# A change to a kernel

A Trainium2 kernel in raw Bass. Each change is traced through the code before it is run; then its result is given, and at the end why.

## The inputs

From the reference program:

~~~python
kernel_name = 'mk_macaron_d1_jaxref_r8_382a0a'
~~~

The reference program's inputs, by name, type and shape:

~~~text
L0_attn_x: float32 [1, 1024, 256]
L0_attn_Wq: float32 [256, 256]
L0_attn_Wk: float32 [256, 64]
L0_attn_Wv: float32 [256, 64]
L0_attn_Wo: float32 [256, 256]
L0_attn_bo: float32 [256]
L0_ffn_router_weight: float32 [8, 256]
L0_ffn_e_score_correction_bias: float32 [8]
L0_ffn_gate_w: float32 [8, 176, 256]
L0_ffn_up_w: float32 [8, 176, 256]
L0_ffn_down_w: float32 [8, 256, 176]
L0_ffn_shared_gate_w: float32 [352, 256]
L0_ffn_shared_up_w: float32 [352, 256]
L0_ffn_shared_down_w: float32 [256, 352]
~~~

## The kernel

This version passes the check below. Parts that the changes do not touch are left out, as marked.

~~~python
from contextlib import ExitStack
import concourse.bass as bass
from concourse import mybir
F32 = mybir.dt.float32
F32R = mybir.dt.float32r
BF16 = mybir.dt.bfloat16
I32 = mybir.dt.int32
ALU = mybir.AluOpType
ACT = mybir.ActivationFunctionType
AX_X = mybir.AxisListType.X
P = 128
T = 1024
TT = T // P
H = 256
HC = H // P
E = 8
NG = 4
I_MOE = 176
I_SHARED = 352
SH_BLOCKS = -(-I_SHARED // P)
RT_BLOCKS = E * I_MOE // P
BLOCKS = SH_BLOCKS + RT_BLOCKS
HALF = 512
STEPS = 2 * BLOCKS
WARM = 18
LAST = BLOCKS - 2
GU = 4 * P
WB = GU + H
SCALE = 2.5
EPS = 1e-5
HEADS = 16
KV = 4
QG = HEADS // KV
D = 16
UNITS = TT * KV
QK_SCALE = 0.25
NEG = -1e30
GR = 2 * D
C_WQ = 0
C_WK = C_WQ + HC * QG * P
C_WV = C_WK + HC * P
C_WO = C_WV + HC * KV * D
C_RW = C_WO + QG * H
C_END = C_RW + HC * E
def macaron_kernel(nc, x_in, w_blocks, w_small, row_kind, router_bias, out_bias, out):
    with ExitStack() as ctx:
        def sb(name, shape, dt=F32, stack=ctx):
            return stack.enter_context(nc.sbuf_tensor(name, shape, dt))
        def sem(name):
            return ctx.enter_context(nc.semaphore(name))
        psum = ctx.enter_context(nc.psum_tensor("psum", [P, 8, 512], F32))
        bank = [psum[:, i, :] for i in range(8)]
        x = sb("x", [P, TT, H])
        xh = sb("xh", [P, HC, T], F32R)
        xl = sb("xl", [P, HC, T], F32R)
        wraw = sb("wraw", [P, BLOCKS, WB])
        wh = sb("wh", [P, 2, WB], F32R)
        wl = sb("wl", [P, 2, WB], F32R)
        ah = sb("ah", [P, C_RW], F32R)
        al = sb("al", [P, C_RW], F32R)
        rw = sb("rw", [P, HC, 2, E], F32R)
        ident = sb("ident", [P, P])
        zeros = sb("zeros", [P, 512], BF16)
        negs = sb("negs", [P, 2 * P], BF16)
        sel_q = sb("sel_q", [P, 2, P])
        vprev = sb("vprev", [P, 2, KV * (P + GR)], F32R)
        vdiff = sb("vdiff", [P, 2, KV * (P + GR)], F32R)
        kinds = sb("kinds", [P, 2])
        rbias = sb("rbias", [P, E])
        obias = sb("obias", [P, H])
        bst = sb("bst", [P, TT, 6])
        mv = sb("mv", [P, TT, 2])
        ve = sb("ve", [P, TT])
        lnv = sb("lnv", [P, TT])
        rs = sb("rs", [P, TT])
        nt = sb("nt", [P, 2, TT])
        r8 = sb("r8", [P, 8, TT * E])
        r4 = sb("r4", [P, 4, TT * NG])
        r16 = sb("r16", [P, 2, TT * NG * NG])
        tie4 = sb("tie4", [P, NG, NG])
        tie8 = sb("tie8", [P, E, E])
        cwt = sb("cwt", [TT * E, P])
        with ExitStack() as ffn_stack:
            cwb = sb("cwb", [P, RT_BLOCKS + 1, T], F32, ffn_stack)
            act_h = sb("act_h", [P, 4, HALF], F32, ffn_stack)
            hh = sb("hh", [P, 4, HALF], F32R, ffn_stack)
            hl = sb("hl", [P, 4, HALF], F32R, ffn_stack)
        with ExitStack() as attn_stack:
            vf = sb("vf", [P, TT + 1, KV, D], F32, attn_stack)
            vd = sb("vd", [P, TT, KV, D], F32, attn_stack)
            vc = sb("vc", [P, TT + 1, KV, GR], F32R, attn_stack)
            vdc = sb("vdc", [P, TT, KV, GR], F32R, attn_stack)
            kh = sb("kh", [P, T], F32R, attn_stack)
            kl = sb("kl", [P, T], F32R, attn_stack)
            qs = sb("qs", [P, QG, T], F32R, attn_stack)
            qh = sb("qh", [P, 2, HALF], F32R, attn_stack)
            qb = sb("qb", [P, 2, HALF], F32, attn_stack)
            qring = sb("qring", [P, 2, 2, QG * P], F32R, attn_stack)
            kring = sb("kring", [P, 2, 2, 2 * P], F32R, attn_stack)
            nmax = sb("nmax", [P, 2, QG], F32, attn_stack)
            prob = sb("prob", [P, 2, QG * P], F32, attn_stack)
            pall = sb("pall", [P, 2, 2, QG * P], F32R, attn_stack)
            pcur = sb("pcur", [P, 2, 2, QG * P], F32R, attn_stack)
            idle_p = sb("idle_p", [P, 4], F32, attn_stack)
            idle = sb("idle", [P, 4], F32, attn_stack)
            psums = sb("psums", [P, 2, KV, QG], F32, attn_stack)
            rsums = sb("rsums", [P, KV, QG], F32, attn_stack)
            rexp = sb("rexp", [P, QG, KV, GR], F32, attn_stack)
            rden = sb("rden", [P, QG * P], F32, attn_stack)
            att = sb("att", [P, QG * P], F32, attn_stack)
            oh = sb("oh", [P, QG * P], F32R, attn_stack)
            ol = sb("ol", [P, QG * P], F32R, attn_stack)
        wsm = cwb[:, RT_BLOCKS - 2:RT_BLOCKS + 1, :].rearrange("p a b -> p (a b)")
        xn = act_h[:, :, :].rearrange("p a (b n) -> p (a b) n", n=H)
        cw_dram = nc.dram_tensor("cw_dram", (TT * E, P), F32, kind="Internal").ap()
        s_x = [sem(f"s_x{k}") for k in range(2)]
        s_w = [sem(f"s_w{k}") for k in range(3)]
        s_small = sem("s_small")
        s_router = sem("s_router")
        s_rh = sem("s_rh")
        s_rl = sem("s_rl")
        s_const = sem("s_const")
        s_pool = sem("s_pool")
        s_zeros = sem("s_zeros")
        s_ah = sem("s_ah")
        s_al = sem("s_al")
        s_dve = sem("s_dve")
        s_ve = sem("s_ve")
        s_ln = sem("s_ln")
        s_rs = sem("s_rs")
        s_xn = sem("s_xn")
        s_xt = sem("s_xt")
        s_xh = sem("s_xh")
        s_xl = sem("s_xl")
        s_lp = sem("s_lp")
        s_logit = sem("s_logit")
        s_er = sem("s_er")
        s_cw = sem("s_cw")
        s_cwt = sem("s_cwt")
        s_cwc = sem("s_cwc")
        s_cwd = sem("s_cwd")
        s_cwb = [sem(f"s_cwb{k}") for k in range(3)]
        s_ones = sem("s_ones")
        s_guh = sem("s_guh")
        s_gul = sem("s_gul")
        s_dwh = sem("s_dwh")
        s_dwl = sem("s_dwl")
        s_g = sem("s_g")
        s_u = sem("s_u")
        s_silu = sem("s_silu")
        s_cwm = sem("s_cwm")
        s_h = sem("s_h")
        s_hh = sem("s_hh")
        s_hl = sem("s_hl")
        s_down = sem("s_down")
        s_fin = sem("s_fin")
        s_xb = sem("s_xb")
        s_kp = sem("s_kp")
        s_kh = sem("s_kh")
        s_kl = sem("s_kl")
        s_vp = sem("s_vp")
        s_v = sem("s_v")
        s_qp = sem("s_qp")
        s_qh = sem("s_qh")
        s_qb = sem("s_qb")
        s_qd = sem("s_qd")
        s_qs = sem("s_qs")
        s_pads = sem("s_pads")
        s_ring = [sem(f"s_ring{k}") for k in range(2)]
        s_qk = [sem(f"s_qk{k}") for k in range(2)]
        s_sel = sem("s_sel")
        s_nm = sem("s_nm")
        s_exp = [sem(f"s_exp{k}") for k in range(2)]
        s_pt = [sem(f"s_pt{k}") for k in range(2)]
        s_pah = [sem(f"s_pah{k}") for k in range(2)]
        s_pal = [sem(f"s_pal{k}") for k in range(2)]
        s_pm = sem("s_pm")
        s_vz = sem("s_vz")
        s_vd = sem("s_vd")
        s_vch = sem("s_vch")
        s_vcl = sem("s_vcl")
        s_vr = [sem(f"s_vr{k}") for k in range(2)]
        s_av = sem("s_av")
        s_rd = sem("s_rd")
        s_rexp = sem("s_rexp")
        s_rt = sem("s_rt")
        s_rden = sem("s_rden")
        s_att = sem("s_att")
        s_oh = sem("s_oh")
        s_ol = sem("s_ol")
        s_wo = sem("s_wo")
        s_x2 = sem("s_x2")
        s_out = sem("s_out")
        PAIRS = TT // 2
        block = ctx.enter_context(nc.Block())
        def small_part(k):
            return slice(k * C_RW // 3, (k + 1) * C_RW // 3)
        def block_cols(b, a, z):
            if isinstance(b, int):
                return wraw[:, b, a:z]
            return wraw[:, bass.ds(b, 1), a:z].rearrange("p a n -> p (a n)")
        def diagonal(v, k):
            return v[:, k, :].rearrange("p (g n) -> p g n", g=KV)[:, :, 0:GR]
        def expert_runs(b):
            at, runs = 0, []
            while at < P:
                e = (b * P + at) // I_MOE
                n = min(P - at, (e + 1) * I_MOE - b * P - at)
                runs.append((at, n, e))
                at += n
            return runs
        def stage_of(b):
            return (b > 0) + (b > 4)
        N_CWB = [sum(len(expert_runs(b)) for b in range(RT_BLOCKS) if stage_of(b) == k) for k in range(3)]
        @block.sync
        def _(sp):
            x_tiles = x_in.rearrange("a (t p) h -> p (a t) h", p=P)
            sp.dma_start(x[:, 0:4, :], x_tiles[:, 0:4, :]).then_inc(s_x[0], 16)
            sp.dma_start(wraw[:, 0, :], w_blocks[:, 0, :]).then_inc(s_w[0], 16)
            sp.dma_start(x[:, 4:8, :], x_tiles[:, 4:8, :]).then_inc(s_x[1], 16)
            sp.dma_start(wraw[:, 1, :], w_blocks[:, 1, :]).then_inc(s_w[1], 16)
            sp.dma_start(wsm[:, C_RW:C_END], w_small[:, C_RW:C_END]).then_inc(s_router, 16)
            sp.dma_start(kinds[:], row_kind).then_inc(s_const, 16)
            sp.dma_start(rbias[:], router_bias.partition_broadcast(P)).then_inc(s_const, 16)
            sp.dma_start(obias[:], out_bias.partition_broadcast(P)).then_inc(s_const, 16)
            sp.dma_start(wsm[:, 0:C_RW], w_small[:, 0:C_RW]).then_inc(s_small, 16)
            for b in range(2, BLOCKS, 3):
                sp.dma_start(wraw[:, b:b + 3, :], w_blocks[:, b:b + 3, :]).then_inc(s_w[2], 16)
            def combine_weights(f):
                sp.wait_ge(s_cwc, f + 1)
                sp.dma_start(cw_dram, cwt[:]).then_inc(s_cwd, 16)
                sp.wait_ge(s_cwd, 16 * (f + 1))
                rows = cw_dram.rearrange("(e t) p -> e (t p)", e=E)
                for b in range(RT_BLOCKS):
                    if f == 0 and b == RT_BLOCKS - 3:
                        sp.wait_ge(s_al, 3)
                    for at, n, e in expert_runs(b):
                        sp.dma_start(cwb[at:at + n, b + 1, :], rows[e, :].partition_broadcast(n)).then_inc(s_cwb[stage_of(b)], 16)
            def to_places(i, k, first=False):
                if not first:
                    sp.wait_ge(s_qs, 2 * QG)
                    sp.wait_ge(s_kl, 2)
                    sp.wait_ge(s_qk[1], 4 * i - 4)
                alone = isinstance(i, int) and i == 0
                a = P if alone else 0
                w = slice(0, P) if alone else bass.ds(i * P - P, 2 * P)
                for d in range(2):
                    for c in range(2):
                        for g in range(2):
                            at = 2 * GR * g + GR * d
                            fr = 2 * GR * c + GR * g
                            sp.dma_start(qring[at:at + GR, k, c, :].rearrange("p (h q) -> p h q", h=QG).bitcast(F32),
                                         qs[fr:fr + GR, :, bass.ds(i * P, P)].bitcast(F32)).then_inc(s_ring[k], 16)
                            sp.dma_start(kring[at:at + GR, k, c, a:2 * P].bitcast(F32),
                                         (kh, kl)[d][fr:fr + GR, w].bitcast(F32)).then_inc(s_ring[k], 16)
                if not first:
                    sp.wait_ge(s_vcl, 4)
                    sp.wait_ge(s_av, 4 * i - 4)
                for dst, src in ((vprev, vc), (vdiff, vdc)):
                    v = src[:, bass.ds(i, 1), :, :].rearrange("p a g w -> p (a g) w")
                    sp.dma_start(diagonal(dst, k).bitcast(F32), v.bitcast(F32)).then_inc(s_vr[k], 16)
            combine_weights(0)
            sp.wait_ge(s_qs, QG)
            sp.wait_ge(s_kl, 1)
            sp.wait_ge(s_vcl, 2)
            to_places(0, 0, True)
            to_places(1, 1, True)
            with sp.Fori(1, TT // 2) as j:
                for k in range(2):
                    to_places(2 * j + k, k)
            combine_weights(1)
            out_tiles = out.rearrange("a (t p) h -> p (a t) h", p=P)
            for b in range(PAIRS):
                sp.wait_ge(s_fin, PAIRS + b + 1)
                sp.dma_start(out_tiles[:, 2 * b:2 * b + 2, :], x[:, 2 * b:2 * b + 2, :]).then_inc(s_out, 16)
            sp.wait_ge(s_out, 16 * PAIRS)
        @block.gpsimd
        def _(pool):
            pool.memset(ident[:], 0.0).then_inc(s_pool, 1)
            pool.memset(zeros[:], 0.0).then_inc(s_zeros, 1)
            pool.memset(negs[:, 0:P], 1.0 / (2 * GR))
            pool.memset(negs[:, P:2 * P], NEG)
            pool.memset(tie4[:], 1.0).then_inc(s_pool, 1)
            pool.memset(tie8[:], 1.0).then_inc(s_pool, 1)
            pool.wait_ge(s_pool, 3)
            pool.affine_select(out=ident[:], in_=ident[:], compare_op=ALU.not_equal, fill=1.0, base=0,
                               pattern=[[-1, P]], channel_multiplier=1).then_inc(s_pool, 1)
            pool.affine_select(out=tie4[:], in_=tie4[:], compare_op=ALU.is_gt, fill=0.0, base=0,
                               pattern=[[1, NG], [-1, NG]], channel_multiplier=0).then_inc(s_pool, 1)
            pool.affine_select(out=tie8[:], in_=tie8[:], compare_op=ALU.is_gt, fill=0.0, base=0,
                               pattern=[[1, E], [-1, E]], channel_multiplier=0).then_inc(s_pool, 1)
            pool.memset(sel_q[:], 1.0)
            pool.memset(vprev[:].bitcast(F32), 0.0)
            pool.memset(vdiff[:].bitcast(F32), 0.0).then_inc(s_pads, 1)
            pool.wait_ge(s_pads, 1)
            pool.affine_select(out=sel_q[:], in_=sel_q[:], compare_op=ALU.is_ge, fill=0.0, base=0,
                               pattern=[[0, 2], [-1, P]], channel_multiplier=1).then_inc(s_pads, 1)
            def low_gate_up(b, r, n):
                pool.wait_ge(s_guh, n)
                pool.tensor_tensor(wl[:, r, 0:GU], block_cols(b, 0, GU), wh[:, r, 0:GU].bitcast(F32),
                                   ALU.subtract).then_inc(s_gul, 1)
            def low_down(b, r, n):
                pool.wait_ge(s_dwh, n)
                pool.tensor_tensor(wl[:, r, GU:WB], block_cols(b, GU, WB), wh[:, r, GU:WB].bitcast(F32),
                                   ALU.subtract).then_inc(s_dwl, 1)
            def first_low_parts(f):
                for b in range(2):
                    low_gate_up(b, b, BLOCKS * f + b + 1)
                    low_down(b, b, BLOCKS * f + b + 1)
            def low_parts(f):
                n = BLOCKS * f + 1
                low_gate_up(2, 0, n + 2)
                with pool.Fori(1, LAST // 2) as j:
                    for k in range(2):
                        low_gate_up(2 * j + k + 1, 1 - k, n + 2 * j + k + 1)
                        low_down(2 * j + k, k, n + 2 * j + k)
                low_gate_up(LAST + 1, 1, n + LAST + 1)
                low_down(LAST, 0, n + LAST)
                low_down(LAST + 1, 1, n + LAST + 1)
            pool.memset(cwb[:, 0, :], 1.0).then_inc(s_ones, 1)
            first_low_parts(0)
            pool.wait_ge(s_rh, 1)
            pool.tensor_tensor(rw[:, :, 1, :], wsm[:, C_RW:C_END].rearrange("p (c e) -> p c e", c=HC),
                               rw[:, :, 0, :].bitcast(F32), ALU.subtract).then_inc(s_rl, 1)
            for k in range(3):
                pool.wait_ge(s_ah, k + 1)
                w = small_part(k)
                pool.tensor_tensor(al[:, w], wsm[:, w], ah[:, w].bitcast(F32), ALU.subtract).then_inc(s_al, 1)
            low_parts(0)
            pool.memset(vf[:, 0, :, :], 0.0)
            pool.memset(vc[:, 0, :, :].bitcast(F32), 0.0).then_inc(s_vz, 1)
            pool.wait_ge(s_vz, 1)
            for h in range(2):
                a, z = h * TT // 2, (h + 1) * TT // 2
                pool.wait_ge(s_v, h + 1)
                pool.tensor_tensor(vd[:, a:z], vf[:, a + 1:z + 1, :, :], vf[:, a:z, :, :], ALU.subtract).then_inc(s_vd, 1)
                pool.wait_ge(s_vch, 2 * h + 1)
                pool.tensor_tensor(vc[:, a + 1:z + 1, :, D:GR], vf[:, a + 1:z + 1, :, :],
                                   vc[:, a + 1:z + 1, :, 0:D].bitcast(F32), ALU.subtract).then_inc(s_vcl, 1)
                pool.wait_ge(s_vch, 2 * h + 2)
                pool.tensor_tensor(vdc[:, a:z, :, D:GR], vd[:, a:z], vdc[:, a:z, :, 0:D].bitcast(F32),
                                   ALU.subtract).then_inc(s_vcl, 1)
            first_low_parts(1)
            pool.wait_ge(s_const, 48)
            def own_tile(j, k, first=False):
                u, s = 8 * j + k, k % 2
                if not (first and k < 2):
                    pool.wait_ge(s_av, u - 1)
                for w, there in ((0, s_pah[1]), (1, s_pal[1])):
                    pool.wait_ge(there, u + 1)
                    pool.tensor_tensor(idle_p[:, 2 * s + w:2 * s + w + 1], kinds[:, 0:1], kinds[:, 1:2], ALU.add)
                    pool.affine_select(out=pcur[:, s, w, :].rearrange("p (h q) -> p h q", h=QG),
                                       in_=pall[:, s, w, :].rearrange("p (h q) -> p h q", h=QG),
                                       compare_op=ALU.is_ge, fill=0.0, base=0,
                                       pattern=[[0, QG], [1, P]], channel_multiplier=-1).then_inc(s_pm, 1)
            def heads_low(i):
                pool.wait_ge(s_oh, i + 1)
                if not (isinstance(i, int) and i == 0):
                    pool.wait_ge(s_wo, i)
                pool.tensor_tensor(ol[:], att[:], oh[:].bitcast(F32), ALU.subtract).then_inc(s_ol, 1)
                xs = x[:, i, :] if isinstance(i, int) else x[:, bass.ds(i, 1), :].rearrange("p a n -> p (a n)")
                pool.tensor_tensor(xs, xs, obias[:], ALU.add).then_inc(s_xb, 1)
            def unit_pair(j, first=False):
                for k in range(8):
                    if k == 6:
                        heads_low(2 * j)
                    if k == 2 and not first:
                        heads_low(2 * j - 1)
                    own_tile(j, k, first)
            unit_pair(0, True)
            with pool.Fori(1, TT // 2) as j:
                unit_pair(j)
# ... lines 373 to 375 left out
        def _(act):
            def inv_std(p, h):
                ts = slice(h * TT // 2, (h + 1) * TT // 2)
                act.wait_ge(s_ve, 2 * p + h + 1)
                act.activation(lnv[:, ts], ve[:, ts], ACT.Ln).then_inc(s_ln, 1)
                act.wait_ge(s_ln, 4 * p + 2 * h + 1)
                act.activation(rs[:, ts], lnv[:, ts], ACT.Exp, scale=-0.5).then_inc(s_ln, 1)
            def highs(p, h):
                for b in (2 * h, 2 * h + 1):
                    act.wait_ge(s_xt, PAIRS * p + b + 1)
                    act.activation(xh[:, :, 2 * P * b:2 * P * (b + 1)],
                                   bank[b].rearrange("p (c n) -> p c n", c=HC), ACT.Copy).then_inc(s_xh, 1)
            def high_gate_up(b, r, last):
                if last is not None:
                    act.wait_ge(s_u, last + 1)
                act.activation(wh[:, r, 0:GU], block_cols(b, 0, GU), ACT.Copy).then_inc(s_guh, 1)
            def high_down(b, r, last):
                if last is not None:
                    act.wait_ge(s_down, last + 1)
                act.activation(wh[:, r, GU:WB], block_cols(b, GU, WB), ACT.Copy).then_inc(s_dwh, 1)
# ... lines 396 to 420 left out
            def first_blocks(f, b):
                if f == 0:
                    act.wait_ge(s_w[b], 16)
                high_gate_up(b, b, STEPS * f - 2 + b if f else None)
                high_down(b, b, STEPS * f - 2 + b if f else None)
            def ffn(f):
                def split_small(k):
                    if f == 0:
                        act.activation(ah[:, small_part(k)], wsm[:, small_part(k)], ACT.Copy).then_inc(s_ah, 1)
                half_step(f, 0, 0, first=True)
                if f == 0:
                    act.wait_ge(s_small, 16)
                split_small(0)
                half_step(f, 0, 1, first=True)
                split_small(1)
                act.wait_ge(s_logit, f + 1)
                act.activation(r8[:, 0, :], r8[:, 1, :], ACT.Exp, scale=-1.0).then_inc(s_er, 1)
                half_step(f, 0, 2, first=True)
                split_small(2)
                if f == 0:
                    act.wait_ge(s_w[2], 16 * 4)
                half_step(f, 0, 3, first=True)
                half_step(f, 1, 0)
                act.wait_ge(s_cwt, f + 1)
# ... lines 445 to 450 left out
                for k in range(4):
                    half_step(f, LAST // 2, k, last=True)
            act.preload_act_table_set("natural_log_exp_and_others")
            for h in range(2):
# ... lines 455 to 461 left out
            for h in range(2):
# ... lines 463 to 466 left out
                act.wait_ge(s_kp, h + 1)
                act.activation(kh[:, HALF * h:HALF * (h + 1)], bank[4], ACT.Copy).then_inc(s_kh, 1)
                for g in range(QG):
                    n = QG * h + g
                    act.wait_ge(s_qp, n + 1)
                    if n >= 2:
                        act.wait_ge(s_qs, n - 1)
                    act.activation(qh[:, n % 2, :], bank[5 + g % 2], ACT.Copy, scale=QK_SCALE).then_inc(s_qh, 1)
                    if g % 2 == 0:
                        act.activation(qb[:, 0, :], bank[5], ACT.Copy, scale=kinds[:, 0:1]).then_inc(s_qb, 1)
                    if n == 1:
                        highs(1, 1)
# ... lines 479 to 486 left out
            def unit(j, k, first=False):
# ... lines 488 to 495 left out
                for h in range(QG):
                    lo = (h % 2) * 2 * P
                    if h % 2 == 0:
                        act.wait_ge(s_nm, 2 * u + h // 2 + 1)
                    i = act.activation(prob[:, s, h * P:(h + 1) * P], bank[2 * s + h // 2][:, lo:lo + P],
                                       ACT.Exp, bias=nmax[:, s, h:h + 1], accum_out=psums[:, k // 4, k % 4, h:h + 1])
                    if h % 2:
                        i.then_inc(s_exp[h // 2], 1)
                if k in (1, 5) and not (first and k == 1):
                    inverse_sums(2 * j + (-1 if k == 1 else 0))
                if k in (2, 6) and not (first and k == 2):
                    heads_high(2 * j + (-1 if k == 2 else 0))
            def probs_high(u, s, first):
                for b in range(2):
                    act.wait_ge(s_pt[b], u + 1)
                    if not first and b == 0:
                        act.wait_ge(s_av, u - 1)
                    act.activation(pall[:, s, 0, 2 * P * b:2 * P * (b + 1)], bank[4 + 3 * b][:, 0:2 * P], ACT.Copy)\
                       .then_inc(s_pah[b], 1)
            def inverse_sums(i):
                act.wait_ge(s_rt, i + 1)
                if not (isinstance(i, int) and i == 0):
                    act.wait_ge(s_att, i)
                act.activation(rden[:], bank[5], ACT.Copy).then_inc(s_rden, 1)
            def heads_high(i):
                act.wait_ge(s_att, i + 1)
                if not (isinstance(i, int) and i == 0):
                    act.wait_ge(s_wo, i)
                act.activation(oh[:], att[:], ACT.Copy).then_inc(s_oh, 1)
            for k in range(8):
                unit(0, k, True)
            with act.Fori(1, TT // 2) as j:
                for k in range(8):
# ... lines 529 to 537 left out
        def _(pe):
            def prep(p, h):
                if p == 0:
                    pe.wait_ge(s_pool, 6)
                for b in (2 * h, 2 * h + 1):
                    pe.wait_ge(s_xn, PAIRS * p + b + 1)
                    for c in range(HC):
                        for t in range(2):
                            at = (2 * c + t) * P
                            i = pe.transpose(bank[b][:, at:at + P], xn[:, 2 * b + t, c * P:(c + 1) * P], ident[:])
                    i.then_inc(s_xt, 1)
            def product(dst, left, right, n_left=None, first=True):
                pairs = [(0, 0), (0, 1), (1, 0)]
                chunks = len(left[0])
                for c in range(chunks):
                    for n, (a, b) in enumerate(pairs):
                        i = pe.matmul(dst, left[a][c], right[b][c], start=first and c == 0 and n == 0,
                                      stop=c == chunks - 1 and n == 2, skip_group_check=not first)
                return i
            def cols(w, at, n):
                return [w[:, at + c * n:at + (c + 1) * n] for c in range(HC)]
            def gate_up(f, j, k, t, r, first=False):
                s = STEPS * f + 4 * j + k
                if first:
                    pe.wait_ge(s_xl, PAIRS * 2 * f + 2 * t + 2)
                pe.wait_ge(s_gul, BLOCKS * f + 2 * j + r + 1)
                if not (first and k < 2):
                    pe.wait_ge(s_h, s - 1)
                for n, sm in ((0, s_g), (1, s_u)):
                    left = [[w[:, r, (2 * n + c) * P:(2 * n + c + 1) * P] for c in range(HC)] for w in (wh, wl)]
                    right = [[v[:, c, HALF * t:HALF * (t + 1)] for c in range(HC)] for v in (xh, xl)]
                    product(bank[4 + 2 * (k % 2) + n], left, right).then_inc(sm, 1)
            def down(f, j, k, t, r):
                pe.wait_ge(s_dwl, BLOCKS * f + 2 * j + r + 1)
                pe.wait_ge(s_hl, STEPS * f + 4 * j + k + 1)
                for tt in range(4):
                    tile_ = 4 * t + tt
                    dst = bank[tile_ // 2][:, (tile_ % 2) * H:(tile_ % 2 + 1) * H]
                    left = [[v[:, k, tt * P:(tt + 1) * P]] for v in (hh, hl)]
                    right = [[w[:, r, GU:WB]] for w in (wh, wl)]
                    i = product(dst, left, right, first=False)
                i.then_inc(s_down, 1)
            def open_sums(banks):
                for b in banks:
                    pe.matmul(bank[b], zeros[:, 0:P], zeros[:], start=True, stop=False, skip_group_check=True)
            def logits():
                for t in range(TT):
                    for n in range(2 * HC):
                        v, c = (xh, xl)[n // HC], n % HC
                        i = pe.matmul(bank[3][:, t * 2 * E:(t + 1) * 2 * E], v[:, c, t * P:(t + 1) * P],
                                      rw[:, c, :, :].rearrange("p a e -> p (a e)"), start=n == 0, stop=n == 2 * HC - 1)
                i.then_inc(s_lp, 1)
            def ffn(f):
                gate_up(f, 0, 0, 0, 0, True)
                prep(2 * f, 1)
                gate_up(f, 0, 1, 0, 1, True)
                if f == 0:
                    pe.wait_ge(s_rl, 1)
                pe.wait_ge(s_xl, PAIRS * (2 * f + 1))
                logits()
                open_sums((0, 1))
                down(f, 0, 0, 0, 0)
                gate_up(f, 0, 2, 1, 0, True)
                down(f, 0, 1, 0, 1)
                gate_up(f, 0, 3, 1, 1, True)
                pe.wait_ge(s_logit, f + 1)
                open_sums((2, 3))
                gate_up(f, 1, 0, 0, 0)
                down(f, 0, 2, 1, 0)
                pe.wait_ge(s_h, STEPS * f + 4)
                pe.wait_ge(s_cw, f + 1)
                pe.transpose(bank[7][0:TT * E, 0:P], r8[:, 6, :], ident[:]).then_inc(s_cwt, 1)
                pe.wait_ge(s_cwc, f + 1)
                gate_up(f, 1, 1, 1, 0)
                down(f, 0, 3, 1, 1)
                def rest_of_pair(j):
                    gate_up(f, j, 2, 0, 1)
                    down(f, j, 0, 0, 0)
                    gate_up(f, j, 3, 1, 1)
                    down(f, j, 1, 1, 0)
                with pe.Fori(1, LAST // 2 - 1) as j:
                    rest_of_pair(j)
                    gate_up(f, j + 1, 0, 0, 0)
                    down(f, j, 2, 0, 1)
                    gate_up(f, j + 1, 1, 1, 0)
                    down(f, j, 3, 1, 1)
                z = LAST // 2
                rest_of_pair(z - 1)
                gate_up(f, z, 0, 0, 0)
                down(f, z - 1, 2, 0, 1)
                gate_up(f, z, 1, 0, 1)
                down(f, z - 1, 3, 1, 1)
                gate_up(f, z, 2, 1, 0)
                down(f, z, 0, 0, 0)
                down(f, z, 1, 0, 1)
                gate_up(f, z, 3, 1, 1)
                down(f, z, 2, 1, 0)
                down(f, z, 3, 1, 1)
            parts = lambda at, n: [cols(w, at, n) for w in (ah, al)]
            xs = lambda a, z: [[v[:, c, a:z] for c in range(HC)] for v in (xh, xl)]
            pe.wait_ge(s_zeros, 1)
            for n in range(WARM):
                pe.matmul(bank[7], zeros[:, 0:P], zeros[:], start=True, stop=True)
            prep(0, 0)
            ffn(0)
            prep(1, 0)
            for h in range(2):
                pe.wait_ge(s_xl, PAIRS + 2 * h + 2)
                if h:
                    pe.wait_ge(s_kl, h)
                product(bank[4], parts(C_WK, P), xs(HALF * h, HALF * (h + 1))).then_inc(s_kp, 1)
                if h:
                    pe.wait_ge(s_v, h)
                for t in range(TT // 2):
                    at = HALF * h + t * P
                    i = product(bank[7][:, t * KV * D:(t + 1) * KV * D], xs(at, at + P), parts(C_WV, KV * D))
                i.then_inc(s_vp, 1)
                for g in range(QG):
                    n = QG * h + g
                    if n >= 2:
                        pe.wait_ge(s_qs, n - 1)
                    left = [[w[:, C_WQ + (c * QG + g) * P:C_WQ + (c * QG + g + 1) * P] for c in range(HC)] for w in (ah, al)]
                    product(bank[5 + g % 2], left, xs(HALF * h, HALF * (h + 1))).then_inc(s_qp, 1)
                    if n == 1:
                        prep(1, 1)
            def scores(j, k, first):
                u, s, g, r = 8 * j + k, k % 2, k % 4, k // 4
                if g == 0:
                    pe.wait_ge(s_ring[r], 16 * 16 * (j + 1))
                if not (first and k < 2):
                    pe.wait_ge(s_exp[1], u - 1)
                rows = slice(2 * GR * (g % 2), 2 * GR * (g % 2 + 1))
                for h in range(QG):
                    q = qring[rows, r, g // 2, h * P:(h + 1) * P]
                    lo = (h % 2) * 2 * P
                    b = bank[2 * s + h // 2]
                    if first and r == 0:
                        pe.matmul(b[:, lo:lo + P], negs[rows, 0:P], negs[rows, P:2 * P], start=True, stop=True)
                        a, z = P, 2 * P
                    else:
                        a, z = 0, 2 * P
                    i = pe.matmul(b[:, lo + a:lo + z], q, kring[rows, r, g // 2, a:z], start=True, stop=True)
                    if h % 2:
                        i.then_inc(s_qk[h // 2], 1)
            def turn(u, s, first=False):
                for b in range(2):
                    pe.wait_ge(s_exp[b], u + 1)
                    if not first:
                        pe.wait_ge(s_pal[b], u)
                    for h in range(2):
                        at = (2 * b + h) * P
                        i = pe.transpose(bank[4 + 3 * b][:, h * P:(h + 1) * P], prob[:, s, at:at + P], ident[:])
                    i.then_inc(s_pt[b], 1)
            def values(j, g, s, r, first=False):
                i = 2 * j + r
                pe.wait_ge(s_pal[1], 4 * i + g + 1)
                if g == 0:
                    pe.wait_ge(s_vr[r], 32 * (j + 1))
                    if not first:
                        pe.wait_ge(s_att, i)
                cs = slice(g * P, (g + 1) * P)
                for w in range(2):
                    o = g == 0 and w == 0
                    pe.matmul(bank[6], vprev[:, r, cs], pall[:, s, w, :], start=o, stop=False, skip_group_check=True)
                for w in range(2):
                    pe.wait_ge(s_pm, 8 * i + 2 * g + w + 1)
                    m = pe.matmul(bank[6], vdiff[:, r, cs], pcur[:, s, w, :], start=False, stop=g == KV - 1 and w == 1, skip_group_check=True)
                m.then_inc(s_av, 1)
            def turn_sums(i):
                pe.wait_ge(s_rexp, i + 1)
                if not (isinstance(i, int) and i == 0):
                    pe.wait_ge(s_x2, i)
                for h in range(QG):
                    m = pe.transpose(bank[5][:, h * P:(h + 1) * P], rexp[:, h, :, :].rearrange("p g r -> p (g r)"), ident[:])
                m.then_inc(s_rt, 1)
            def project(i):
                pe.wait_ge(s_ol, i + 1)
                left = [[v[:, h * P:(h + 1) * P] for h in range(QG)] for v in (oh, ol)]
                right = [[w[:, C_WO + h * H:C_WO + (h + 1) * H] for h in range(QG)] for w in (ah, al)]
                product(bank[5][:, 0:H], left, right).then_inc(s_wo, 1)
            def step(j, k, first=False):
                scores(j, k, first)
                if not (first and k == 0):
                    turn(8 * j + k - 1, (k + 1) % 2, first and k == 1)
                if k in (5, 1) and not (first and k == 1):
                    turn_sums(2 * j + (0 if k == 5 else -1))
                if not (first and k < 2):
                    values(j + (k - 2) // 8, (k - 2) % 4, k % 2, ((k - 2) // 4) % 2, first and k < 6)
                if k in (0, 4) and not (first):
                    project(2 * j + (-1 if k == 4 else -2))
            for k in range(8):
                if k == 1:
                    pe.wait_ge(s_kl, 2)
                    pe.wait_ge(s_qs, 2 * QG)
                step(0, k, True)
            with pe.Fori(1, TT // 2) as j:
                for k in range(8):
                    step(j, k)
            turn(UNITS - 1, 1)
            values(TT // 2 - 1, 2, 0, 1)
            project(TT - 2)
            turn_sums(TT - 1)
            values(TT // 2 - 1, 3, 1, 1)
            project(TT - 1)
            prep(2, 0)
            ffn(1)
        @block.vector
        def _(dve):
            links = [0]
            def link(i):
                links[0] += 1
                i.then_inc(s_dve, 1)
                dve.wait_ge(s_dve, links[0])
            def bn(h):
                for t in range(h * TT // 2, (h + 1) * TT // 2):
                    i = dve.bn_stats(bst[:, t, :], x[:, t, :])
                link(i)
            def variance(h):
                tiles = range(h * TT // 2, (h + 1) * TT // 2)
                ts = slice(tiles[0], tiles[-1] + 1)
                for t in tiles:
                    i = dve.bn_aggr(mv[:, t, :], bst[:, t, :])
                link(i)
                dve.tensor_scalar(ve[:, ts], mv[:, ts, 1], EPS, None, ALU.add).then_inc(s_ve, 1)
            def norm(p, h):
                tiles = range(h * TT // 2, (h + 1) * TT // 2)
                ts = slice(tiles[0], tiles[-1] + 1)
                dve.wait_ge(s_ln, 4 * p + 2 * h + 2)
                link(dve.scalar_tensor_tensor(out=nt[:, 0, ts], in0=ve[:, ts], scalar=-0.5, in1=rs[:, ts],
# ... lines 767 to 775 left out
            def lows(p, h):
                for b in (2 * h, 2 * h + 1):
                    dve.wait_ge(s_xh, PAIRS * p + b + 1)
                    cs = slice(2 * P * b, 2 * P * (b + 1))
                    dve.tensor_tensor(xl[:, :, cs], bank[b].rearrange("p (c n) -> p c n", c=HC),
                                      xh[:, :, cs].bitcast(F32), ALU.subtract).then_inc(s_xl, 1)
            def route_scores(f):
                dve.wait_ge(s_lp, f + 1)
                lg = bank[3][:, 0:2 * TT * E].rearrange("p (t a e) -> p t a e", a=2, e=E)
                link(dve.tensor_copy(v3(r8[:, 0, :], E), lg[:, :, 0, :]))
                dve.tensor_tensor(v3(r8[:, 1, :], E), lg[:, :, 1, :], v3(r8[:, 0, :], E), ALU.add).then_inc(s_logit, 1)
            def rank(vals, n, tie, above, equal, dst):
                a = vals.unsqueeze(3).to_broadcast([P, TT, n, n])
                b = vals.unsqueeze(2).to_broadcast([P, TT, n, n])
                v4 = lambda ap: ap.rearrange("p (t i j) -> p t i j", i=n, j=n)
                dve.tensor_tensor(v4(above), b, a, ALU.is_gt)
                link(dve.tensor_tensor(v4(equal), b, a, ALU.is_equal))
                q = equal.rearrange("p (t m) -> p t m", t=TT)
                link(dve.tensor_tensor(q, q, tie[:].rearrange("p i j -> p (i j)").unsqueeze(1).to_broadcast([P, TT, n * n]), ALU.mult))
                link(dve.tensor_tensor(above, above, equal, ALU.add))
                link(dve.tensor_reduce(dst, above.rearrange("p (m j) -> p m j", j=n), AX_X, ALU.add))
# ... lines 797 to 812 left out
            def route_experts(f):
                big = cwb[:, 3, :].rearrange("p (a n) -> p a n", a=2)
                rank(v3(r8[:, 4, :], E), E, tie8, big[:, 0, :], big[:, 1, :], r8[:, 5, :])
                link(dve.tensor_scalar(r8[:, 5, :], r8[:, 5, :], 2.0, None, ALU.is_lt))
                link(dve.tensor_tensor(r8[:, 5, :], r8[:, 5, :], r8[:, 2, :], ALU.mult))
                link(dve.tensor_reduce(r4[:, 3, 0:TT], v3(r8[:, 5, :], E), AX_X, ALU.add))
                link(dve.tensor_scalar(r4[:, 3, 0:TT], r4[:, 3, 0:TT], 1e-20, None, ALU.add))
                link(dve.reciprocal(r4[:, 3, TT:2 * TT], r4[:, 3, 0:TT]))
                link(dve.tensor_scalar(r4[:, 3, TT:2 * TT], r4[:, 3, TT:2 * TT], SCALE, None, ALU.mult))
                cw = r8[:, 6, :].rearrange("p (e t) -> p t e", e=E)
                dve.tensor_tensor(cw, v3(r8[:, 5, :], E), r4[:, 3, TT:2 * TT].unsqueeze(2).to_broadcast([P, TT, E]),
                                  ALU.mult).then_inc(s_cw, 1)
# ... lines 825 to 838 left out
            def finish(f, h):
                dve.wait_ge(s_down, STEPS * (f + 1) - 2 + 2 * h)
                for b in (2 * h, 2 * h + 1):
                    xs = x[:, 2 * b:2 * b + 2, :].rearrange("p t h -> p (t h)")
                    i = dve.scalar_tensor_tensor(out=xs, in0=bank[b], scalar=0.5, in1=xs, op0=ALU.mult, op1=ALU.add)
                    i.then_inc(s_fin, 1)
            def ffn(f):
                def row_of(b, t):
                    if isinstance(b, int):
                        b = max(b - SH_BLOCKS + 1, 0)
                        return cwb[:, b, HALF * t:HALF * (t + 1)]
                    return cwb[:, bass.ds(b - SH_BLOCKS + 1, 1), HALF * t:HALF * (t + 1)].rearrange("p a n -> p (a n)")
                def pair(j):
                    for k in range(4):
                        half_step(f, j, k, row_of(2 * j + k // 2, k % 2))
# ... lines 854 to 877 left out
                if f == 0:
                    dve.wait_ge(s_fin, 2)
                    bn(0)
                half_step(f, z, 3, row_of(LAST + 1, 1), (lambda: variance(0)) if f == 0 else None)
                if f == 0:
                    norm(1, 0)
# ... lines 884 to 895 left out
            def keys_low(h):
                cs = slice(HALF * h, HALF * (h + 1))
                dve.wait_ge(s_kh, h + 1)
                dve.tensor_tensor(kl[:, cs], bank[4], kh[:, cs].bitcast(F32), ALU.subtract).then_inc(s_kl, 1)
            def take_values(h):
                dve.wait_ge(s_vp, h + 1)
                dve.tensor_copy(vf[:, 1 + h * TT // 2:1 + (h + 1) * TT // 2, :, :],
                                bank[7][:, 0:TT // 2 * KV * D].rearrange("p (t g d) -> p t g d", t=TT // 2, g=KV)).then_inc(s_v, 1)
            def both_parts(h):
                for g in range(QG):
                    n = QG * h + g
                    dve.wait_ge(s_qh, n + 1)
                    if g % 2:
                        dve.tensor_scalar(qb[:, 1, :], bank[6], kinds[:, 0:1], None, ALU.mult).then_inc(s_qd, 1)
                        dve.wait_ge(s_qd, n // 2 + 1)
                    else:
                        dve.wait_ge(s_qb, n // 2 + 1)
                    dve.scalar_tensor_tensor(out=qs[:, g, HALF * h:HALF * (h + 1)],
                                             in0=qh[:, n % 2, :].bitcast(F32), scalar=kinds[:, 1:2], in1=qb[:, n % 2, :],
                                             op0=ALU.mult, op1=ALU.add).then_inc(s_qs, 1)
                    if n == 1:
# ... lines 917 to 928 left out
            def pick_max(j, k):
                u, s = 8 * j + k, k % 2
                for b in range(2):
                    v = bank[2 * s + b].rearrange("p (h w k) -> p h w k", h=2, w=2)
                    dve.wait_ge(s_qk[b], u + 1)
                    dve.memset(idle[:, 2 * s + b:2 * s + b + 1], 0.0)
                    dve.copy_predicated(v[:, :, 0, :], sel_q[:].bitcast(I32), v[:, :, 1, :]).then_inc(s_sel, 1)
                for b in range(2):
                    v = bank[2 * s + b].rearrange("p (h w k) -> p h w k", h=2, w=2)
                    dve.wait_ge(s_sel, 2 * u + b + 1)
                    dve.tensor_reduce(nmax[:, s, 2 * b:2 * b + 2], v[:, :, 0, :], AX_X, ALU.max, negate=True).then_inc(s_nm, 1)
            def probs_low(u, s):
                for b in range(2):
                    cs = slice(2 * P * b, 2 * P * (b + 1))
                    dve.wait_ge(s_pah[b], u + 1)
                    dve.tensor_tensor(pall[:, s, 1, cs], bank[4 + 3 * b][:, 0:2 * P], pall[:, s, 0, cs].bitcast(F32),
                                      ALU.subtract).then_inc(s_pal[b], 1)
            def invert_sums(i, k):
                dve.wait_ge(s_exp[1], 4 * i + 4)
                dve.reciprocal(rsums[:], psums[:, k, :, :]).then_inc(s_rd, 1)
                if not (isinstance(i, int) and i == 0):
                    dve.wait_ge(s_rt, i)
                dve.wait_ge(s_rd, i + 1)
                dve.tensor_copy(rexp[:], rsums[:].rearrange("p g h -> p h g").unsqueeze(3).to_broadcast([P, QG, KV, GR]))\
                   .then_inc(s_rexp, 1)
            def normalise(i):
                dve.wait_ge(s_av, 4 * i + 4)
                if not (isinstance(i, int) and i == 0):
                    dve.wait_ge(s_ol, i)
                dve.wait_ge(s_rden, i + 1)
                dve.tensor_tensor(att[:], bank[6], rden[:], ALU.mult).then_inc(s_att, 1)
            def add_heads(i):
                dve.wait_ge(s_wo, i + 1)
                dve.wait_ge(s_xb, i + 1)
                xs = x[:, i, :] if isinstance(i, int) else x[:, bass.ds(i, 1), :].rearrange("p a n -> p (a n)")
                dve.tensor_tensor(xs, bank[5][:, 0:H], xs, ALU.add).then_inc(s_x2, 1)
            def step(j, k, first=False):
# ... lines 966 to 976 left out
                if k in (0, 4) and not first:
                    add_heads(2 * j + (-1 if k == 4 else -2))
            dve.wait_ge(s_pads, 2)
            for k in range(8):
                step(0, k, True)
            with dve.Fori(1, TT // 2) as j:
                for k in range(8):
# ... lines 984 to 1000 left out
def _lay_out(np, a):
    def hidden_rows(shared, routed):
        pad = np.zeros((SH_BLOCKS * P - I_SHARED, H), np.float32)
        rows = np.concatenate([shared, pad, routed.reshape(E * I_MOE, H)])
        return rows.reshape(BLOCKS, P, H)
    gate = hidden_rows(a["L0_ffn_shared_gate_w"], a["L0_ffn_gate_w"]).reshape(BLOCKS, P, HC, P)
    up = hidden_rows(a["L0_ffn_shared_up_w"], a["L0_ffn_up_w"]).reshape(BLOCKS, P, HC, P)
# ... lines 1008 to 1027 left out
def kernel(**inputs):
    import numpy as np
    import concourse.bacc as bacc
    from concourse import mybir as _mybir
    from concourse.bass_utils import run_bass_kernel_spmd as run
    nc = bacc.Bacc("TRN2", target_bir_lowering=False, num_devices=1)
    arrays = {k: np.ascontiguousarray(v) for k, v in _lay_out(np, {k: np.asarray(v) for k, v in inputs.items()}).items()}
    args = [nc.dram_tensor(k, v.shape, _mybir.dt.from_np(v.dtype), kind="ExternalInput").ap() for k, v in arrays.items()]
    out = nc.dram_tensor("out_dram", (1, T, H), F32, kind="ExternalOutput").ap()
    macaron_kernel(nc, *args, out)
    return run(nc, [arrays], core_ids=[0]).results[0]["out_dram"]
~~~

## The check

Each version is built for the chip and then run in the instruction-level simulator with its race detector on. The run must end, and the outputs must be finite and agree with the reference within bounds. A version can fail by a data race, a semaphore race, a deadlock, NaN or inf, wrong values, a read of memory that it has not written, or a refusal by the build. The simulator fills memory that was never written with NaN and refuses most reads of bytes that still belong to an earlier tile.

## Change 1, to the kernel above

~~~diff
--- before.py
+++ after.py
@@ -93,14 +93,15 @@
             kh = sb("kh", [P, T], F32R, attn_stack)
             kl = sb("kl", [P, T], F32R, attn_stack)
             qs = sb("qs", [P, QG, T], F32R, attn_stack)
-            qh = sb("qh", [P, 2, HALF], F32R, attn_stack)
-            qb = sb("qb", [P, 2, HALF], F32, attn_stack)
+            keys = sb("keys", [P, 2, T], F32R, attn_stack)
             qring = sb("qring", [P, 2, 2, QG * P], F32R, attn_stack)
             kring = sb("kring", [P, 2, 2, 2 * P], F32R, attn_stack)
             nmax = sb("nmax", [P, 2, QG], F32, attn_stack)
             prob = sb("prob", [P, 2, QG * P], F32, attn_stack)
             pall = sb("pall", [P, 2, 2, QG * P], F32R, attn_stack)
             pcur = sb("pcur", [P, 2, 2, QG * P], F32R, attn_stack)
+            qh = pcur[:, 0, :, :]
+            qb = prob
             idle_p = sb("idle_p", [P, 4], F32, attn_stack)
             idle = sb("idle", [P, 4], F32, attn_stack)
             psums = sb("psums", [P, 2, KV, QG], F32, attn_stack)
@@ -166,6 +167,7 @@
         s_qd = sem("s_qd")
         s_qs = sem("s_qs")
         s_pads = sem("s_pads")
+        s_keys = [sem(f"s_keys{k}") for k in range(2)]
         s_ring = [sem(f"s_ring{k}") for k in range(2)]
         s_qk = [sem(f"s_qk{k}") for k in range(2)]
         s_sel = sem("s_sel")
@@ -236,23 +238,28 @@
                         sp.wait_ge(s_al, 3)
                     for at, n, e in expert_runs(b):
                         sp.dma_start(cwb[at:at + n, b + 1, :], rows[e, :].partition_broadcast(n)).then_inc(s_cwb[stage_of(b)], 16)
+            def place_keys(h):
+                sp.wait_ge(s_kl, h + 1)
+                cs = slice(HALF * h, HALF * (h + 1))
+                for d in range(2):
+                    for c in range(2):
+                        for g in range(2):
+                            to, fr = 2 * GR * g + GR * d, 2 * GR * c + GR * g
+                            sp.dma_start(keys[to:to + GR, c, cs].bitcast(F32), (kh, kl)[d][fr:fr + GR, cs].bitcast(F32))\
+                              .then_inc(s_keys[h], 16)
             def to_places(i, k, first=False):
                 if not first:
                     sp.wait_ge(s_qs, 2 * QG)
-                    sp.wait_ge(s_kl, 2)
                     sp.wait_ge(s_qk[1], 4 * i - 4)
                 alone = isinstance(i, int) and i == 0
-                a = P if alone else 0
                 w = slice(0, P) if alone else bass.ds(i * P - P, 2 * P)
+                sp.dma_start(kring[:, k, :, (P if alone else 0):2 * P].bitcast(F32), keys[:, :, w].bitcast(F32)).then_inc(s_ring[k], 16)
                 for d in range(2):
                     for c in range(2):
                         for g in range(2):
-                            at = 2 * GR * g + GR * d
-                            fr = 2 * GR * c + GR * g
-                            sp.dma_start(qring[at:at + GR, k, c, :].rearrange("p (h q) -> p h q", h=QG).bitcast(F32),
+                            to, fr = 2 * GR * g + GR * d, 2 * GR * c + GR * g
+                            sp.dma_start(qring[to:to + GR, k, c, :].rearrange("p (h q) -> p h q", h=QG).bitcast(F32),
                                          qs[fr:fr + GR, :, bass.ds(i * P, P)].bitcast(F32)).then_inc(s_ring[k], 16)
-                            sp.dma_start(kring[at:at + GR, k, c, a:2 * P].bitcast(F32),
-                                         (kh, kl)[d][fr:fr + GR, w].bitcast(F32)).then_inc(s_ring[k], 16)
                 if not first:
                     sp.wait_ge(s_vcl, 4)
                     sp.wait_ge(s_av, 4 * i - 4)
@@ -260,11 +267,14 @@
                     v = src[:, bass.ds(i, 1), :, :].rearrange("p a g w -> p (a g) w")
                     sp.dma_start(diagonal(dst, k).bitcast(F32), v.bitcast(F32)).then_inc(s_vr[k], 16)
             combine_weights(0)
+            place_keys(0)
             sp.wait_ge(s_qs, QG)
-            sp.wait_ge(s_kl, 1)
             sp.wait_ge(s_vcl, 2)
+            sp.wait_ge(s_keys[0], 8 * 16)
             to_places(0, 0, True)
             to_places(1, 1, True)
+            place_keys(1)
+            sp.wait_ge(s_keys[1], 8 * 16)
             with sp.Fori(1, TT // 2) as j:
                 for k in range(2):
                     to_places(2 * j + k, k)
@@ -663,7 +673,7 @@
             def scores(j, k, first):
                 u, s, g, r = 8 * j + k, k % 2, k % 4, k // 4
                 if g == 0:
-                    pe.wait_ge(s_ring[r], 16 * 16 * (j + 1))
+                    pe.wait_ge(s_ring[r], 9 * 16 * (j + 1))
                 if not (first and k < 2):
                     pe.wait_ge(s_exp[1], u - 1)
                 rows = slice(2 * GR * (g % 2), 2 * GR * (g % 2 + 1))
@@ -673,10 +683,9 @@
                     b = bank[2 * s + h // 2]
                     if first and r == 0:
                         pe.matmul(b[:, lo:lo + P], negs[rows, 0:P], negs[rows, P:2 * P], start=True, stop=True)
-                        a, z = P, 2 * P
+                        i = pe.matmul(b[:, lo + P:lo + 2 * P], q, kring[rows, r, g // 2, P:2 * P], start=True, stop=True)
                     else:
-                        a, z = 0, 2 * P
-                    i = pe.matmul(b[:, lo + a:lo + z], q, kring[rows, r, g // 2, a:z], start=True, stop=True)
+                        i = pe.matmul(b[:, lo:lo + 2 * P], q, kring[rows, r, g // 2, :], start=True, stop=True)
                     if h % 2:
                         i.then_inc(s_qk[h // 2], 1)
             def turn(u, s, first=False):
~~~

### Trace

1. The diff, in order.
   - Buffers: `qh` and `qb` stop being tensors. `keys` [P, 2, T] F32R is added. `qh = pcur[:, 0, :, :]` and `qb = prob` become second names.
   - Semaphores: `s_keys[0..1]` are added.
   - `place_keys(h)`: eight DMAs from `kh`/`kl` to `keys`, each adding 16 to `s_keys[h]`.
   - `to_places`: the `s_kl >= 2` wait goes. The eight `kring` DMAs become one from `keys`. The `qring` DMAs stay, with `at` renamed `to`.
   - SP order: `place_keys(0)` comes before the `s_qs` wait, an `s_keys[0]` wait is added, and `place_keys(1)` with its wait stands before the loop.
   - PE `scores`: the ring wait goes from 16·16 to 9·16 per trip, and the matmul column range is spelled out.

2. Space and addresses. `keys` takes 2·1024·4 = 8192 bytes per partition. The removed `qh` and `qb` took 4096 each. The total is unchanged, and every later attention tensor stays at its address. Shapes: `pcur[:, 0, :, :]` is [P, 2, 512] F32R, matching the old `qh`; `prob` is [P, 2, 512] F32, matching the old `qb`. The aliases are made after `pcur` and `prob` exist. Build space closes.

3. Overlay with the FFN stack. From the stack base: `vf` 2304, `vd` 2048, `vc` 4608, `vdc` 4096, `kh` and `kl` 4096 each, `qs` 16384, so `keys` is at 37632–45824, `qring` to 54016, `kring` to 58112, `nmax` to 58144, `prob` to 62240, `pall` to 70432, `pcur` to 78624 (up to alignment). FFN side: `cwb` is 12 rows of 4096 to 49152, `act_h` (also `xn`) to 57344, `hh` to 65536, `hl` to 73728. So `keys` lies over `cwb` rows 9 to 11 (also `wsm`), `qb` over `hh`, and `qh` over the tail of `hl`.

4. Can `place_keys(0)` overwrite `cwb` data still needed? It waits `s_kl >= 1`, posted by `keys_low(0)`. That needs `s_kh`, from `s_kp`, from PE `product` behind all `down` calls of `ffn(0)`. Each `down` waited `s_hl`, which for the routed blocks is produced from the combine weights. `wsm` has been split before low parts are used in that `product`. `kl` itself lies just below over `cwb` and was already written at this point. All old uses are behind the wait.

5. Can the first writes to `qb` and `qh` overwrite `hh`/`hl` while PE reads them? ACT writes after `act.wait_ge(s_qp, n + 1)`, and PE posts `s_qp` after every `down` of `ffn(0)`. The Trainium skill (TensorE: Matmul & The Clock Gate) states that MATMULs start and complete in program order. DVE's `qb[:, 1, :]` follows `s_qh`. `xn`, which `prep(1, 1)` still reads in this phase, ends at 57344, below `prob`. No overlap with live data.

6. Does a prob write meet a pending read under the name `qb`? The last reads are n = 6 (slot 0) and n = 7 (slot 1), by DVE's `scalar_tensor_tensor`. ACT's first writes are in unit 0, slot 0, after `act.wait_ge(s_nm, 2 * u + h // 2 + 1)`, so `s_nm >= 1`. That comes from `tensor_reduce` in `pick_max(0, 0)`, itself after `dve.wait_ge(s_sel, 1)` on a `copy_predicated` issued behind the projection code. The skill's PSUM page calls the VectorE queue strict FIFO, so the n = 6 read lies at least two finished operations back when `s_nm` reaches 1. For slot 1, unit 1 needs `scores(0, 1)`, and PE waits `s_qs >= 2 * QG` = 8 before step 1. Both slots are ordered. Some lines of `both_parts`, `unit` and DVE `step` are left out; the printed waits carry this without them.

7. Does `pcur[:, 0]` get written while `qh` is read? The first writer is Pool's `own_tile(0, 0)`, after `pool.wait_ge(s_pah[1], 1)`. `s_pah[1]` follows `s_pt[1]`, from `turn(0, 0)` in PE step 1, after `s_qs >= 8`. All eight `qh` reads have then finished. The in-phase reuse of the two slots keeps its `s_qs >= n - 1` waits: n = 2 needs 1, n = 7 needs 6.

8. `place_keys` mapping. `GR` = 32. For d, c, g, destination rows are 64g + 32d and source rows 64c + 32g, identical to the removed `at` and `fr`. The four (g, d) pairs give 0, 32, 64, 96; with c in {0, 1} every partition and both planes are filled, 512 columns per half. `kh` of the half is complete before `kl`, since `keys_low` waits `s_kh`. Eight DMAs give 128 = `8 * 16`, the full total of each semaphore.

9. First trips of the `kring` load. Tile 0: `kring[:, 0, :, 128:256]` from `keys` columns 0–127. Tile 1: `bass.ds(0, 256)`, columns 0–255. Both lie in half 0, covered by `s_keys[0] >= 128`. Dim 0 is all 128 partitions on both sides and the shapes are [128, 2, 128] and [128, 2, 256]. Tile 0 leaves columns 0–127 of slot 0 unwritten, but `scores` with `first and r == 0` reads only `P:2 * P` and takes the other scores from `negs`.

10. Is `place_keys(1)` a race with those two loads? It writes columns 512–1023 of each plane, and the in-flight loads read 0–255 of each plane. The bytes are disjoint. The same half-split shape already exists for `qs`, whose first tiles are read in half 0 before `s_qs` reaches 8.

11. Later trips. i = 2: columns 128–383; i = 4: 384–639, across the halves; i = 7: 768–1023, ending at T. All come after `sp.wait_ge(s_keys[1], 8 * 16)`, which also covers the removed `s_kl >= 2`. In-bounds and written.

12. Ring count. Each tile now posts 1 + 8 = 9 DMAs, 144. PE waits 144(j + 1): 144, 288, up to 576 at j = 3. Could a second round's increments satisfy an earlier wait? Round i waits `s_qk[1] >= 4 * i - 4`; for i = 2 that is 4, all units of tile 0, whose PE wait already saw 144. Reuse of slot data is closed by the same line.

13. Is there a cycle from moving SP's blocking wait? `place_keys(1)` needs `keys_low(1)`, which needs PE's second K product. That needs `s_kl >= 1`, `s_v`, `s_qs` and `s_xl`, none depending on SP's later DMAs. PE reaches unit 0 only after its projections. No cycle.

14. End of `keys` life. `combine_weights(1)` rewrites `cwb` after `s_cwc >= 2`, in `ffn(1)`, after PE has waited every `s_ring` total. `kring` writes over the old `xn` stay behind `s_qs >= QG`, which follows `prep(1, 1)` in PE order.

15. Forecast: no fault is met on the printed path. The riskiest new access is ACT's unit 0 write to `prob` over `qb`, closed by `act.wait_ge(s_nm, ...)` behind DVE's ordered projection reads. The version is expected to pass, with some doubt left to the omitted lines.

Verdict before the run: it passes the check (chance of passing: 88 in 100).

### Result

The version passed the check.

## Why change 1 passed

A near version failed with a data race:

~~~text
RaceCondition: Single-core race (core 0)
WRITE(keys) without proper synchronization with prior op WRITE(act_h) which is DVE instruction #177, but this WRITE is only synchronized with DVE instructions through #173. The current op is SDMA packets on HWDGE queue of SP (qSPDynamicHW) engines 0,1,2,3,4,5,6,7,8,9,10,11,12,13,14,15 (#34 on engine 0).
[cut]
~~~

From that version to this one:

~~~diff
--- before.py
+++ after.py
@@ -94,7 +94,7 @@
             kl = sb("kl", [P, T], F32R, attn_stack)
             qs = sb("qs", [P, QG, T], F32R, attn_stack)
+            keys = sb("keys", [P, 2, T], F32R, attn_stack)
             qring = sb("qring", [P, 2, 2, QG * P], F32R, attn_stack)
             kring = sb("kring", [P, 2, 2, 2 * P], F32R, attn_stack)
-            keys = sb("keys", [P, 2, T], F32R, attn_stack)
             nmax = sb("nmax", [P, 2, QG], F32, attn_stack)
             prob = sb("prob", [P, 2, QG * P], F32, attn_stack)
~~~

Rule, from the code and the message: `ffn_stack` closes before `attn_stack` opens, so their tensors share bytes, and a DMA write there must be ordered after the old tensor's last accesses. The weakest place is `keys` against `act_h`, which is also `xn`. `place_keys(0)` waits only for `sp.wait_ge(s_kl, h + 1)`, when `xn` may still be filling and `prep(1, 1)` may have yet to read it.

In the passing version `keys` directly follows `qs`: bytes 37632 to 45824 from the stack base, ignoring padding. `cwb` ends at 49152 and `act_h` runs to 57344, so `keys` covers only old `cwb` rows 9 to 11, finished by then. `qring` and `kring` lie partly over `act_h`, but their loads also wait `sp.wait_ge(s_qs, QG)`.

In the near version `keys` followed `kring`, at 49920 to 58112. Plane 1 of half 0 is 54016 to 56064, over `xn` tiles 4 to 6. The message names WRITE(keys) against WRITE(act_h), DVE #177, with DVE synchronized only through #173. Likely #177 is a second-half `xn` write; those lines are left out. The moved declaration is the only difference.

On a chip. No chip run of this version is shown, and a pass in the simulator leaves that open.

The trace in hindsight. Step 3 decided it, by placing `keys` at "37632–45824", over `cwb` only; steps 4 and 5 add the wait and where `xn` ends. The trace never asked about `keys` against `xn` directly, and its last step named `prob` over `qb` as riskiest instead. False step: 4, "`kl` itself lies just below"; `kl` ends at 21248, and the 16384 bytes of `qs` lie between it and `keys`. Step 14 covers `kring` over `xn` but leaves out `qring`, which the same `s_qs` wait holds back. Step 13 lists `s_v` among the needs of the second K product, but PE waits `s_v` only after that product; its conclusion stands. Steps 6 and 14 lean partly on left-out lines. The pass settles, for the simulator, the doubt over `qb` and `qh` as second names and the count of 9 per tile.

To carry over. When a new tensor filled by an early DMA joins a stack whose bytes an earlier stack used, add up its offset from the declaration order and check the DMA's waits against the last write and read of each old tensor beneath it.
